# A change to a kernel

A Trainium2 kernel in Tile for eight cores. Each change is traced through the code before it is run; then its result is given, and at the end why.

## The inputs

From the reference program:

~~~python
kernel_name = 'mk_macaron_d1_jaxref_r4_77d11f'
_drawn_inputs = setup_float32
def setup_float32(seed: int=0):
    np.random.seed(seed)
    _w = jnp.asarray
    def _L0_attn_setup():
        import jax, jax.numpy as jnp
        import numpy as np
        D_MODEL = 512
        N_HEAD = 16
        HEAD_DIM = D_MODEL // N_HEAD
        SCALE = 1.0 / HEAD_DIM ** 0.5
        key = jax.random.key(0)
        kx, kq, kk, kv, ko = jax.random.split(key, 5)
        std = 1.0 / np.sqrt(D_MODEL)
        return {'x': jax.random.normal(kx, (2, 512, D_MODEL), dtype=jnp.float32), 'w_q': jax.random.normal(kq, (D_MODEL, D_MODEL), dtype=jnp.float32) * std, 'w_k': jax.random.normal(kk, (D_MODEL, D_MODEL), dtype=jnp.float32) * std, 'w_v': jax.random.normal(kv, (D_MODEL, D_MODEL), dtype=jnp.float32) * std, 'w_o': jax.random.normal(ko, (D_MODEL, D_MODEL), dtype=jnp.float32) * std}
    _L0_attn_in = _L0_attn_setup()
    def _L0_ffn_setup():
        import jax, jax.numpy as jnp
        import numpy as np
        @jax.custom_vjp
        def ste_sign(x):
            return jnp.sign(x)
        def _ste_fwd(x):
            return (jnp.sign(x), None)
        def _ste_bwd(_, g):
            return (g,)
        ste_sign.defvjp(_ste_fwd, _ste_bwd)
        D_MODEL = 512
        D_HIDDEN = 2048
        key = jax.random.key(0)
        k_x, k_up, k_dn = jax.random.split(key, 3)
        x = jax.random.normal(k_x, (2, 512, D_MODEL), dtype=jnp.float32)
        up_weight = jax.random.normal(k_up, (D_HIDDEN, D_MODEL), dtype=jnp.float32) * 0.02
        down_weight = jax.random.normal(k_dn, (D_MODEL, D_HIDDEN), dtype=jnp.float32) * 0.02
        up_scale = jnp.ones((D_HIDDEN,), dtype=jnp.float32)
        down_scale = jnp.ones((D_MODEL,), dtype=jnp.float32)
        output_scale = jnp.ones((1,), dtype=jnp.float32)
        return {'x': x, 'up_weight': up_weight, 'down_weight': down_weight, 'up_scale': up_scale, 'down_scale': down_scale, 'output_scale': output_scale}
    _L0_ffn_in = _L0_ffn_setup()
    _d = {'L0_attn_x': _L0_attn_in['x'], 'L0_attn_w_q': _L0_attn_in['w_q'], 'L0_attn_w_k': _L0_attn_in['w_k'], 'L0_attn_w_v': _L0_attn_in['w_v'], 'L0_attn_w_o': _L0_attn_in['w_o'], 'L0_ffn_up_weight': _L0_ffn_in['up_weight'], 'L0_ffn_down_weight': _L0_ffn_in['down_weight'], 'L0_ffn_up_scale': _L0_ffn_in['up_scale'], 'L0_ffn_down_scale': _L0_ffn_in['down_scale'], 'L0_ffn_output_scale': _L0_ffn_in['output_scale']}
    _x0 = _d['L0_attn_x']
    _d['L0_attn_x'] = jax.random.normal(jax.random.fold_in(jax.random.key(0), 1), (2, 2048, 512), dtype=_x0.dtype)
    del _x0
    return _d
def setup_float32(seed=0):
    import zlib
    import numpy as np
    out = dict(_drawn_inputs(seed))
    spreads = {'L0_ffn_up_scale': (1.0, 0.2), 'L0_ffn_down_scale': (1.0, 0.2)}
    factors = {'L0_attn_w_q': 8.0, 'L0_attn_w_k': 8.0, 'L0_attn_w_v': 8.0, 'L0_attn_w_o': 8.0}
    for name, (base, spread) in spreads.items():
        noise = np.random.default_rng([zlib.crc32(name.encode()), seed]).standard_normal(out[name].shape)
        drawn = base * np.exp(spread * noise) if base else spread * noise
        out[name] = jnp.asarray(drawn.astype(out[name].dtype))
    for name, factor in factors.items():
        out[name] = (out[name] * factor).astype(out[name].dtype)
    return out
def setup_inputs():
    return {k: jnp.asarray(v).astype(jnp.bfloat16) for k, v in setup_float32(0).items()}
~~~

## The kernel

This version passes the check below.

~~~python
import numpy as np
from concourse import mybir
import concourse.bass as bass
from concourse.masks import make_identity
BF = mybir.dt.bfloat16
F32 = mybir.dt.float32
ALU = mybir.AluOpType
ACTF = mybir.ActivationFunctionType
AX = mybir.AxisListType
RG = [list(range(8))]
EPS = 1e-5
ONE2 = float(np.array([0x3F803F80], dtype=np.uint32).view(np.float32)[0])
def input_shard_spec():
    a = ("core_a", "core_b", "hbm")
    return {
        "L0_attn_x": (None, a, None),
        "L0_ffn_up_weight": (a, None),
        "L0_ffn_up_scale": (a,),
        "L0_ffn_down_weight": (None, a),
        "L0_attn_w_q": (a, None),
        "L0_attn_w_k": (a, None),
        "L0_attn_w_v": (a, None),
        "L0_attn_w_o": (None, a),
    }
def kernel(tc, ins, outs):
    nc = tc.nc
    out = outs[0]
    x_d = ins["L0_attn_x"]
    with (
        tc.sbuf_pool(name="const", bufs=1) as cst,
        tc.sbuf_pool(name="wnat", bufs=1) as wnat,
        tc.sbuf_pool(name="act", bufs=2) as act,
        tc.sbuf_pool(name="work", bufs=3) as wk,
        tc.sbuf_pool(name="big", bufs=1) as big,
        tc.psum_pool(name="pu", bufs=3) as pu,
        tc.psum_pool(name="ppv", bufs=1) as ppv,
        tc.psum_pool(name="pm", bufs=1) as pm,
    ):
        nc.scalar.preload_act_table_set("natural_log_exp_and_others")
        xt = [cst.tile([128, 2, 512], BF, name=f"xt{b}") for b in range(2)]
        usc_n = wnat.tile([32, 128], BF, name="usc_n")
        os_sb = cst.tile([128, 1], BF, name="os_sb")
        wu = wnat.tile([128, 2, 512], BF, name="wu")
        wd = wnat.tile([128, 4, 256], BF, name="wd")
        wqk = wnat.tile([128, 512], BF, name="wqk")
        wv = wnat.tile([64, 512], BF, name="wv")
        wo = wnat.tile([128, 4, 64], BF, name="wo")
        nc.sync.dma_start(out=wu[:], in_=ins["L0_ffn_up_weight"].rearrange("(a p) d -> p a d", p=128))
        nc.scalar.dma_start(out=usc_n[0:2, :], in_=ins["L0_ffn_up_scale"].rearrange("(a p) -> a p", p=128))
        nc.scalar.dma_start(out=usc_n[2:6, :], in_=ins["L0_ffn_down_scale"].rearrange("(a p) -> a p", p=128))
        nc.scalar.dma_start(out=os_sb[:], in_=ins["L0_ffn_output_scale"][:].unsqueeze(0).to_broadcast([128, 1]))
        nc.sync.dma_start(out=xt[0][:], in_=x_d[0].rearrange("(t p) d -> p t d", p=128))
        nc.sync.dma_start(out=wd[:], in_=ins["L0_ffn_down_weight"].rearrange("(a p) h -> p a h", p=128))
        nc.sync.dma_start(out=wqk[0:64], in_=ins["L0_attn_w_q"][:, :])
        nc.sync.dma_start(out=wqk[64:128], in_=ins["L0_attn_w_k"][:, :])
        nc.sync.dma_start(out=wv[:], in_=ins["L0_attn_w_v"][:, :])
        nc.sync.dma_start(out=wo[:], in_=ins["L0_attn_w_o"].rearrange("(a p) e -> p a e", p=128))
        nc.sync.dma_start(out=xt[1][:], in_=x_d[1].rearrange("(t p) d -> p t d", p=128))
        ident = cst.tile([128, 128], BF, name="ident")
        make_identity(nc, ident[:])
        eps = cst.tile([128, 1], F32, name="eps")
        nc.vector.memset(eps[:], EPS)
        ones = cst.tile([128, 32], BF, name="ones")
        nc.vector.memset(ones[:], 1.0)
        qks = cst.tile([128, 1], F32, name="qks")
        nc.vector.memset(qks[0:64], 32.0 ** -0.5)
        nc.vector.memset(qks[64:128], 1.0)
        Gq = [cst.tile([128, 4, 8, 64], BF, name=f"Gq{b}") for b in range(2)]
        Gk = [cst.tile([128, 2048], BF, name=f"Gk{b}") for b in range(2)]
        Vt = [cst.tile([128, 16, 64], BF, name=f"Vt{b}") for b in range(2)]
        for b in range(2):
            for r in (32, 96):
                nc.gpsimd.memset(Gk[b][r:r + 32].bitcast(F32), ONE2)
                nc.gpsimd.memset(Gq[b][r:r + 32].rearrange("p g s t -> p (g s t)").bitcast(F32), 0.0)
        mneg = [cst.tile([128, 4, 128], BF, name=f"mneg{i}") for i in range(2)]
        for m in mneg:
            nc.gpsimd.memset(m[:], 0.0)
        uT = cst.tile([128, 2, 8, 512], BF, name="uT")
        dT = cst.tile([128, 8, 2, 512], BF, name="dT")
        wT = cst.tile([128, 8, 4, 192], BF, name="wT")
        woT = cst.tile([128, 4, 512], BF, name="woT")
        def unit(dtype=F32):
            return pu.tile([128, 1024], F32, name="u") if dtype == F32 else pu.tile([128, 2048], BF, name="u")
        def misc(dtype=F32):
            return pm.tile([128, 512], F32, name="m") if dtype == F32 else pm.tile([128, 1024], BF, name="m")
        sc_ps = misc(BF)
        nc.tensor.transpose(sc_ps[:, 0:6], usc_n[0:6, :], ident[0:6, 0:6])
        scl = cst.tile([128, 6], F32, name="scl")
        nc.vector.tensor_copy(scl[:], sc_ps[:, 0:6])
        osf = cst.tile([128, 1], F32, name="osf")
        nc.vector.tensor_copy(osf[:], os_sb[:])
        nc.vector.tensor_scalar(scl[:, 2:6], scl[:, 2:6], osf[:], 0.5, op0=ALU.mult, op1=ALU.mult)
        def ln_stats(xin):
            st = wk.tile([128, 6], F32, name="st")
            mv = wk.tile([128, 4], F32, name="mv")
            nc.vector.bn_stats(st[:], xin)
            nc.vector.bn_aggr(mv[:, 0:2], st[:])
            nc.scalar.activation(mv[:, 2:3], mv[:, 1:2], ACTF.Ln, bias=eps[:])
            nc.scalar.activation(mv[:, 3:4], mv[:, 2:3], ACTF.Exp, scale=-0.5)
            xn = wk.tile([128, 512], BF, name="xn")
            nc.vector.tensor_scalar(xn[:], xin, mv[:, 0:1], mv[:, 3:4], op0=ALU.subtract, op1=ALU.mult)
            return xn
        def ln_tr(xn, xnT_out, ps):
            for dc in range(4):
                nc.tensor.transpose(ps[:, dc * 128:(dc + 1) * 128], xn[:, dc * 128:(dc + 1) * 128], ident[:])
            nc.scalar.copy(xnT_out, ps[:, 0:512].rearrange("p (c t) -> p c t", c=4))
        def gather(dst, src, pattern, sizes=None):
            with tc.collective(replica_groups=RG, shared_outs=[dst], sems=1) as cc:
                inc = cc.remote_dma_broadcast_einops(dst, src, remote_sem=cc.sems[0], repeat=pattern, sizes=sizes)
                cc.wait_inc(cc.sems[0], inc, acquire=[dst])
        uTs = wnat.tile([128, 2, 512], BF, name="uTs")
        dTs = wnat.tile([128, 2, 512], BF, name="dTs")
        wTs = wnat.tile([128, 4, 192], BF, name="wTs")
        woTs = wnat.tile([64, 512], BF, name="woTs")
        def prep_up():
            nc.scalar.activation(wu[:], wu[:], ACTF.Sign)
            for a in range(2):
                nc.vector.tensor_scalar(wu[:, a, :], wu[:, a, :], scl[:, a:a + 1], None, op0=ALU.mult)
                ps = unit(BF)
                for dc in range(4):
                    nc.tensor.transpose(ps[:, dc * 128:(dc + 1) * 128], wu[:, a, dc * 128:(dc + 1) * 128], ident[:])
                nc.vector.tensor_copy(uTs[:, a, :], ps[:, 0:512])
                gather(uT[:, a], uTs[:, a], "R p f -> S p R f")
        def prep_dn():
            nc.scalar.activation(wd[:], wd[:], ACTF.Sign)
            for a in range(4):
                nc.vector.tensor_scalar(wd[:, a, :], wd[:, a, :], scl[:, 2 + a:3 + a], None, op0=ALU.mult)
            ps = unit(BF)
            for i in range(2):
                for a in range(4):
                    nc.tensor.transpose(ps[:, (i * 4 + a) * 128:(i * 4 + a + 1) * 128], wd[:, a, i * 128:(i + 1) * 128], ident[:])
            nc.vector.tensor_copy(dTs[:], ps[:, 0:1024].rearrange("p (i d) -> p i d", i=2))
            gather(dT[:].rearrange("p r i d -> p r (i d)"), dTs[:].rearrange("p i d -> p (i d)"), "R p f -> S p R f")
        def prep_qkv():
            ps = unit(BF)
            for dc in range(4):
                nc.tensor.transpose(ps[:, dc * 256:dc * 256 + 128], wqk[:, dc * 128:(dc + 1) * 128], ident[:])
                nc.tensor.transpose(ps[:, dc * 256 + 128:dc * 256 + 192], wv[:, dc * 128:(dc + 1) * 128], ident[0:64, 0:64])
            nc.vector.tensor_copy(wTs[:], ps[:, 0:1024].rearrange("p (c e) -> p c e", c=4)[:, :, 0:192])
            gather(wT[:].rearrange("p r c e -> p r (c e)"), wTs[:].rearrange("p c e -> p (c e)"), "R p f -> S p R f")
        def prep_wo():
            ps = unit(BF)
            for oc in range(4):
                nc.tensor.transpose(ps[0:64, oc * 128:(oc + 1) * 128], wo[:, oc, :], ident[:])
            nc.vector.tensor_copy(woTs[:], ps[0:64, 0:512])
            gather(woT[:], woTs[:], "R (j q) f -> S (R q) j f", sizes=dict(j=4))
        def ffn_up(xnT, n, hid, alloc, width):
            per = width // n
            for h0 in range(0, 16, per):
                ps = alloc()
                for i in range(per):
                    a, r = divmod(h0 + i, 8)
                    for dc in range(4):
                        nc.tensor.matmul(ps[:, i * n:(i + 1) * n], uT[:, a, r, dc * 128:(dc + 1) * 128],
                                         xnT[:, dc, :], start=dc == 0, stop=dc == 3)
                nc.scalar.activation(hid[:, h0:h0 + per, :], ps[:, 0:width].rearrange("p (k t) -> p k t", k=per), ACTF.Relu)
                yield width * 4 / 1.95
        def ffn_dn(hid, tsl, res_in, res_out, alloc):
            ps = alloc()
            for hc in range(16):
                a, r = divmod(hc, 8)
                nc.tensor.matmul(ps[:, 0:512], hid[:, hc, tsl], dT[:, r, a, :], start=hc == 0, stop=hc == 15)
                if hc % 4 == 3 and hc < 15:
                    yield 4 * 263
            nc.vector.tensor_tensor(res_out, ps[:, 0:512], res_in, op=ALU.add)
            yield 4 * 263
        x1 = [cst.tile([128, 2, 512], F32, name=f"x1_{b}") for b in range(2)]
        qk_sb = [cst.tile([128, 8, 256], BF, name=f"qk{b}") for b in range(2)]
        v_sb = [cst.tile([128, 2, 512], BF, name=f"v{b}") for b in range(2)]
        def prefix(b, alloc, width):
            xnT = act.tile([128, 4, 256], BF, name="xnT")
            xn = [ln_stats(xt[b][:, tt, :]) for tt in range(2)]
            for tt in range(2):
                ln_tr(xn[tt], xnT[:, :, tt * 128:(tt + 1) * 128], misc(BF))
                yield 264
            hid = big.tile([128, 16, 256], BF, name="hid")
            yield from ffn_up(xnT, 256, hid, alloc, width)
            xn = []
            for tt in range(2):
                yield from ffn_dn(hid, slice(tt * 128, tt * 128 + 128), xt[b][:, tt, :], x1[b][:, tt, :], alloc)
                xn.append(ln_stats(x1[b][:, tt, :]))
            for _ in range(3):
                yield 1000
            xnT2 = act.tile([128, 4, 256], BF, name="xnT")
            for tt in range(2):
                ln_tr(xn[tt], xnT2[:, :, tt * 128:(tt + 1) * 128], misc(BF))
                yield 264
            per = width // 256
            for s0 in range(0, 8, per):
                ps = alloc()
                for i in range(per):
                    for dc in range(4):
                        nc.tensor.matmul(ps[:, i * 256:(i + 1) * 256], wT[:, s0 + i, dc, 0:128], xnT2[:, dc, :],
                                         start=dc == 0, stop=dc == 3)
                nc.scalar.activation(qk_sb[b][:, s0:s0 + per, :],
                                     ps[:, 0:width].rearrange("p (k t) -> p k t", k=per), ACTF.Copy, scale=qks[:])
                yield width * 4 / 1.95
            for tt in range(2):
                ps = alloc()
                for dc in range(4):
                    nc.tensor.matmul(ps[:, 0:512], xnT2[:, dc, tt * 128:(tt + 1) * 128], wT[:, :, dc, 128:192],
                                     start=dc == 0, stop=dc == 3)
                nc.scalar.copy(v_sb[b][:, tt, :], ps[:, 0:512])
                yield 1052
            dsts = [Gq[b][0:32], Gq[b][64:96], Gk[b][0:32], Gk[b][64:96]]
            with tc.collective(replica_groups=RG, shared_outs=dsts + [Vt[b][:]], sems=1) as cc:
                inc = 0
                for n in range(4):
                    o = dsts[n] if n < 2 else dsts[n].rearrange("p (r t) -> p r t", r=8)
                    inc += cc.remote_dma_broadcast_einops(
                        o, qk_sb[b][32 * n:32 * n + 32], remote_sem=cc.sems[0],
                        rearrange="R p S (g t) -> S p g R t" if n < 2 else "R p S t -> S p R t",
                        sizes=dict(g=4) if n < 2 else None)
                inc += cc.remote_dma_broadcast_einops(Vt[b][:], v_sb[b][:], remote_sem=cc.sems[0],
                                                      rearrange="R p t (S e) -> S p (R t) e")
                cc.wait_inc(cc.sems[0], inc, acquire=dsts + [Vt[b][:]])
            yield 0
        mx_of = {}
        def s_unit(b, g, i, kc):
            if (b, g) not in mx_of:
                mx_of[(b, g)] = act.tile([128, 4, 2, 4], F32, name="mx")
            mx = mx_of[(b, g)]
            u = unit()
            for h in range(2):
                nc.tensor.matmul(u[:, h * 512:(h + 1) * 512], Gq[b][64 * h:64 * h + 64, g, 2 * i:2 * i + 2, :],
                                 Gk[b][64 * h:64 * h + 64, kc * 512:(kc + 1) * 512], start=True, stop=True)
            nc.vector.tensor_reduce(mx[:, i, :, kc], u[:].rearrange("p (h k) -> p h k", h=2), axis=AX.X, op=ALU.max)
        def s_fin(b, g):
            mx = mx_of[(b, g)]
            mn = mneg[g % 2]
            nc.vector.tensor_reduce(mn[:, :, 32::64], mx[:], axis=AX.X, op=ALU.max, negate=True)
            ps = misc()
            for i in range(4):
                nc.tensor.matmul(ps[:, i * 128:(i + 1) * 128], mn[:, i, :], ident[:], start=True, stop=True)
            for r in (32, 96):
                nc.scalar.copy(Gq[b][r:r + 32, g, :, :],
                               ps[r:r + 32, :].rearrange("p (s t) -> p s t", s=8))
        def e_unit(b, g, kt):
            u = unit()
            for h in range(2):
                nc.tensor.matmul(u[:, h * 512:(h + 1) * 512], Gk[b][64 * h:64 * h + 64, kt * 128:(kt + 1) * 128],
                                 Gq[b][64 * h:64 * h + 64, g, :, :], start=True, stop=True)
            p = wk.tile([128, 2, 512], BF, name="P", bufs=7)
            nc.scalar.activation(p[:], u[:].rearrange("p (h k) -> p h k", h=2), ACTF.Exp)
            return p
        def pv_unit(b, kt, p, acc):
            for h in range(2):
                nc.tensor.matmul(acc[32 * h:32 * h + 32, :], Vt[b][:, kt, 32 * h:32 * h + 32], p[:, h, :],
                                 start=kt == 0, stop=kt == 15)
            for h in range(2):
                nc.tensor.matmul(acc[64 + 32 * h:96 + 32 * h, :], ones[:], p[:, h, :], start=kt == 0, stop=kt == 15)
        aT = {}
        def norm_send(b, g, acc):
            rl = wk.tile([64, 512], F32, name="rl")
            ri = wk.tile([64, 512], F32, name="ri")
            nc.scalar.activation(rl[:], acc[64:128, :], ACTF.Ln)
            nc.scalar.activation(ri[:], rl[:], ACTF.Exp, scale=-1.0)
            at = wk.tile([64, 512], BF, name="at")
            nc.vector.tensor_tensor(at[:], acc[0:64, :], ri[:], op=ALU.mult)
            if g % 2 == 0:
                aT[(b, g // 2)] = cst.tile([128, 4, 128], BF, name=f"aT{b}{g // 2}")
            dst = aT[(b, g // 2)][:, :, g % 2 * 64:g % 2 * 64 + 64]
            with tc.collective(replica_groups=RG, shared_outs=[dst], sems=1) as cc:
                inc = cc.remote_dma_broadcast_einops(dst, at[:], remote_sem=cc.sems[0],
                                                     rearrange="R (j q) (S t) -> S (R q) j t", sizes=dict(j=4, S=8))
                cc.wait_inc(cc.sems[0], inc, acquire=[dst])
        def post(b, tt):
            for _ in range(3):
                yield 1000
            ps = misc()
            a = aT[(b, tt)]
            for j in range(4):
                nc.tensor.matmul(ps[:], a[:, j, :], woT[:, j, :], start=j == 0, stop=j == 3)
            x2 = act.tile([128, 512], F32, name="x2")
            nc.vector.tensor_tensor(x2[:], ps[:], x1[b][:, tt, :], op=ALU.add)
            xn = ln_stats(x2[:])
            yield 1052
            for _ in range(3):
                yield 1000
            xnT = act.tile([128, 4, 128], BF, name="xnT3")
            ln_tr(xn, xnT[:], misc(BF))
            yield 264
            hid = act.tile([128, 16, 128], BF, name="hid3")
            yield from ffn_up(xnT, 128, hid, misc, 512)
            o = act.tile([128, 512], BF, name="o")
            yield from ffn_dn(hid, slice(0, 128), x2[:], o[:], misc)
            ev = big.tile([128, 8, 512], BF, name="ev", bufs=2)
            gather(ev[:], o[:], "R p f -> S p R f")
            nc.sync.dma_start(out=out[b].rearrange("(r t p) d -> t p r d", r=8, t=2)[tt], in_=ev[:])
            yield 0
        prep_up()
        prep_dn()
        prep_qkv()
        for _ in prefix(0, unit, 1024):
            pass
        prep_wo()
        groups = [(b, g) for b in range(2) for g in range(4)]
        fillers = []
        p1 = prefix(1, misc, 512)
        fillers.append(p1)
        def fill(ns):
            while ns > 0 and fillers:
                try:
                    ns -= next(fillers[0])
                except StopIteration:
                    fillers.pop(0)
        with tc.manual_schedule(engines={mybir.EngineType.PE}):
            for k in range(16):
                s_unit(0, 0, k // 4, k % 4)
                if k >= 4:
                    fill(800)
            s_fin(0, 0)
            pend = []
            BLK = 2
            for n, (b, g) in enumerate(groups):
                acc = ppv.tile([128, 512], F32, name="acc")
                nxt = groups[n + 1] if n + 1 < len(groups) else None
                if nxt == (1, 0):
                    while p1 in fillers:
                        fill(1)
                prev = []
                for s in range(16):
                    if nxt is not None:
                        s_unit(nxt[0], nxt[1], s // 4, s % 4)
                    prev.append((s, e_unit(b, g, s)))
                    if s % BLK == BLK - 1:
                        while len(prev) > 1:
                            kt, p = prev.pop(0)
                            pv_unit(b, kt, p, acc)
                    if s % 2 == 1:
                        fill(1000)
                while prev:
                    kt, p = prev.pop(0)
                    pv_unit(b, kt, p, acc)
                if nxt is not None:
                    s_fin(*nxt)
                norm_send(b, g, acc)
                if g % 2 == 1:
                    fillers.append(post(b, g // 2))
            while fillers:
                fill(1)
~~~

## The check

Each version is built for the chip and then run in the instruction-level simulator with its race detector on. The run must end, and the outputs must be finite and agree with the reference within bounds. A version can fail by a data race, a semaphore race, a deadlock, NaN or inf, wrong values, a read of memory that it has not written, or a refusal by the build. The simulator fills memory that was never written with NaN and refuses most reads of bytes that still belong to an earlier tile. Tile gives a tile its slot at its first write; tiles of one tag take their slots in the order in which the code first writes them, while other ready work may be reordered; a deadlock over slots is found when the kernel is built.

## Change 1, to the kernel above

~~~diff
--- before.py
+++ after.py
@@ -1,3 +1,4 @@
+import itertools
 import numpy as np
 from concourse import mybir
 import concourse.bass as bass
@@ -32,11 +33,11 @@
         tc.sbuf_pool(name="act", bufs=2) as act,
         tc.sbuf_pool(name="work", bufs=3) as wk,
         tc.sbuf_pool(name="big", bufs=1) as big,
-        tc.psum_pool(name="pu", bufs=3) as pu,
+        tc.psum_pool(name="psa", bufs=3) as psa,
+        tc.psum_pool(name="pea", bufs=3) as pea,
         tc.psum_pool(name="ppv", bufs=1) as ppv,
         tc.psum_pool(name="pm", bufs=1) as pm,
     ):
-        nc.scalar.preload_act_table_set("natural_log_exp_and_others")
         xt = [cst.tile([128, 2, 512], BF, name=f"xt{b}") for b in range(2)]
         usc_n = wnat.tile([32, 128], BF, name="usc_n")
         os_sb = cst.tile([128, 1], BF, name="os_sb")
@@ -45,11 +46,14 @@
         wqk = wnat.tile([128, 512], BF, name="wqk")
         wv = wnat.tile([64, 512], BF, name="wv")
         wo = wnat.tile([128, 4, 64], BF, name="wo")
-        nc.sync.dma_start(out=wu[:], in_=ins["L0_ffn_up_weight"].rearrange("(a p) d -> p a d", p=128))
+        up_r = ins["L0_ffn_up_weight"].rearrange("(a p) d -> p a d", p=128)
+        nc.sync.dma_start(out=wu[:, 0, :], in_=up_r[:, 0, :])
         nc.scalar.dma_start(out=usc_n[0:2, :], in_=ins["L0_ffn_up_scale"].rearrange("(a p) -> a p", p=128))
+        nc.sync.dma_start(out=wu[:, 1, :], in_=up_r[:, 1, :])
         nc.scalar.dma_start(out=usc_n[2:6, :], in_=ins["L0_ffn_down_scale"].rearrange("(a p) -> a p", p=128))
-        nc.scalar.dma_start(out=os_sb[:], in_=ins["L0_ffn_output_scale"][:].unsqueeze(0).to_broadcast([128, 1]))
         nc.sync.dma_start(out=xt[0][:], in_=x_d[0].rearrange("(t p) d -> p t d", p=128))
+        nc.scalar.preload_act_table_set("natural_log_exp_and_others")
+        nc.sync.dma_start(out=os_sb[:], in_=ins["L0_ffn_output_scale"][:].unsqueeze(0).to_broadcast([128, 1]))
         nc.sync.dma_start(out=wd[:], in_=ins["L0_ffn_down_weight"].rearrange("(a p) h -> p a h", p=128))
         nc.sync.dma_start(out=wqk[0:64], in_=ins["L0_attn_w_q"][:, :])
         nc.sync.dma_start(out=wqk[64:128], in_=ins["L0_attn_w_k"][:, :])
@@ -68,21 +72,32 @@
         Gq = [cst.tile([128, 4, 8, 64], BF, name=f"Gq{b}") for b in range(2)]
         Gk = [cst.tile([128, 2048], BF, name=f"Gk{b}") for b in range(2)]
         Vt = [cst.tile([128, 16, 64], BF, name=f"Vt{b}") for b in range(2)]
-        for b in range(2):
+        mneg = [cst.tile([128, 4, 128], BF, name=f"mneg{i}") for i in range(2)]
+        warm = cst.tile([128, 512], BF, name="warm")
+        nc.vector.memset(warm[:].bitcast(F32), 0.0)
+        def aug_fill(b):
             for r in (32, 96):
+                nc.gpsimd.memset(Gq[b][r:r + 32].rearrange("p g s t -> p (g s t)").bitcast(F32), 0.0)
                 nc.gpsimd.memset(Gk[b][r:r + 32].bitcast(F32), ONE2)
-                nc.gpsimd.memset(Gq[b][r:r + 32].rearrange("p g s t -> p (g s t)").bitcast(F32), 0.0)
-        mneg = [cst.tile([128, 4, 128], BF, name=f"mneg{i}") for i in range(2)]
-        for m in mneg:
-            nc.gpsimd.memset(m[:], 0.0)
+        def warm_up(n):
+            for _ in range(n):
+                ps = misc()
+                nc.tensor.matmul(ps[:], warm[:, 0:128], warm[:], start=True, stop=True)
         uT = cst.tile([128, 2, 8, 512], BF, name="uT")
         dT = cst.tile([128, 8, 2, 512], BF, name="dT")
         wT = cst.tile([128, 8, 4, 192], BF, name="wT")
         woT = cst.tile([128, 4, 512], BF, name="woT")
-        def unit(dtype=F32):
-            return pu.tile([128, 1024], F32, name="u") if dtype == F32 else pu.tile([128, 2048], BF, name="u")
+        def sbank(dtype=F32):
+            return psa.tile([128, 512], F32, name="s") if dtype == F32 else psa.tile([128, 1024], BF, name="s")
+        def ebank(dtype=F32):
+            return pea.tile([128, 512], F32, name="e") if dtype == F32 else pea.tile([128, 1024], BF, name="e")
         def misc(dtype=F32):
             return pm.tile([128, 512], F32, name="m") if dtype == F32 else pm.tile([128, 1024], BF, name="m")
+        def cycle(*fs):
+            it = itertools.cycle(fs)
+            return lambda dtype=F32: next(it)(dtype)
+        unit = cycle(sbank, ebank)
+        warm_up(10)
         sc_ps = misc(BF)
         nc.tensor.transpose(sc_ps[:, 0:6], usc_n[0:6, :], ident[0:6, 0:6])
         scl = cst.tile([128, 6], F32, name="scl")
@@ -144,8 +159,9 @@
                 nc.tensor.transpose(ps[0:64, oc * 128:(oc + 1) * 128], wo[:, oc, :], ident[:])
             nc.vector.tensor_copy(woTs[:], ps[0:64, 0:512])
             gather(woT[:], woTs[:], "R (j q) f -> S (R q) j f", sizes=dict(j=4))
-        def ffn_up(xnT, n, hid, alloc, width):
-            per = width // n
+        def ffn_up(xnT, n, hid, alloc, both=False):
+            per = 512 // n
+            k = 0
             for h0 in range(0, 16, per):
                 ps = alloc()
                 for i in range(per):
@@ -153,55 +169,69 @@
                     for dc in range(4):
                         nc.tensor.matmul(ps[:, i * n:(i + 1) * n], uT[:, a, r, dc * 128:(dc + 1) * 128],
                                          xnT[:, dc, :], start=dc == 0, stop=dc == 3)
-                nc.scalar.activation(hid[:, h0:h0 + per, :], ps[:, 0:width].rearrange("p (k t) -> p k t", k=per), ACTF.Relu)
-                yield width * 4 / 1.95
-        def ffn_dn(hid, tsl, res_in, res_out, alloc):
+                    if (i + 1) * n == 256:
+                        yield 526
+                src = ps[:].rearrange("p (k t) -> p k t", k=per)
+                if both and k % 2:
+                    nc.vector.tensor_scalar_max(hid[:, h0:h0 + per, :], src, 0.0)
+                else:
+                    nc.scalar.activation(hid[:, h0:h0 + per, :], src, ACTF.Relu)
+                k += 1
+                yield 526
+        def ffn_dn(hid, tsl, res_in, res_out, alloc, cols=slice(0, 512)):
             ps = alloc()
+            n = cols.stop - cols.start
             for hc in range(16):
                 a, r = divmod(hc, 8)
-                nc.tensor.matmul(ps[:, 0:512], hid[:, hc, tsl], dT[:, r, a, :], start=hc == 0, stop=hc == 15)
-                if hc % 4 == 3 and hc < 15:
-                    yield 4 * 263
-            nc.vector.tensor_tensor(res_out, ps[:, 0:512], res_in, op=ALU.add)
-            yield 4 * 263
+                nc.tensor.matmul(ps[:, 0:n], hid[:, hc, tsl], dT[:, r, a, cols], start=hc == 0, stop=hc == 15)
+                if hc % 2 == 1 and hc < 15:
+                    yield n * 1.03
+            nc.vector.tensor_tensor(res_out, ps[:, 0:n], res_in, op=ALU.add)
+            yield n * 1.03
         x1 = [cst.tile([128, 2, 512], F32, name=f"x1_{b}") for b in range(2)]
         qk_sb = [cst.tile([128, 8, 256], BF, name=f"qk{b}") for b in range(2)]
         v_sb = [cst.tile([128, 2, 512], BF, name=f"v{b}") for b in range(2)]
-        def prefix(b, alloc, width):
+        def prefix(b, alloc, both=False):
             xnT = act.tile([128, 4, 256], BF, name="xnT")
             xn = [ln_stats(xt[b][:, tt, :]) for tt in range(2)]
             for tt in range(2):
-                ln_tr(xn[tt], xnT[:, :, tt * 128:(tt + 1) * 128], misc(BF))
+                ln_tr(xn[tt], xnT[:, :, tt * 128:(tt + 1) * 128], alloc(BF))
                 yield 264
-            hid = big.tile([128, 16, 256], BF, name="hid")
-            yield from ffn_up(xnT, 256, hid, alloc, width)
+            hid = big.tile([128, 16, 256], BF, name="hid", bufs=2)
+            yield from ffn_up(xnT, 256, hid, alloc, both)
             xn = []
             for tt in range(2):
                 yield from ffn_dn(hid, slice(tt * 128, tt * 128 + 128), xt[b][:, tt, :], x1[b][:, tt, :], alloc)
                 xn.append(ln_stats(x1[b][:, tt, :]))
-            for _ in range(3):
-                yield 1000
+            yield -3000
             xnT2 = act.tile([128, 4, 256], BF, name="xnT")
             for tt in range(2):
-                ln_tr(xn[tt], xnT2[:, :, tt * 128:(tt + 1) * 128], misc(BF))
+                ln_tr(xn[tt], xnT2[:, :, tt * 128:(tt + 1) * 128], alloc(BF))
                 yield 264
-            per = width // 256
-            for s0 in range(0, 8, per):
+            yield -800
+            for s0 in range(0, 8, 2):
                 ps = alloc()
-                for i in range(per):
+                for i in range(2):
                     for dc in range(4):
                         nc.tensor.matmul(ps[:, i * 256:(i + 1) * 256], wT[:, s0 + i, dc, 0:128], xnT2[:, dc, :],
                                          start=dc == 0, stop=dc == 3)
-                nc.scalar.activation(qk_sb[b][:, s0:s0 + per, :],
-                                     ps[:, 0:width].rearrange("p (k t) -> p k t", k=per), ACTF.Copy, scale=qks[:])
-                yield width * 4 / 1.95
+                    if i == 0:
+                        yield 526
+                src, dst = ps[:].rearrange("p (k t) -> p k t", k=2), qk_sb[b][:, s0:s0 + 2, :]
+                if both and s0 % 4:
+                    nc.vector.tensor_scalar(dst, src, qks[:], None, op0=ALU.mult)
+                else:
+                    nc.scalar.activation(dst, src, ACTF.Copy, scale=qks[:])
+                yield 526
             for tt in range(2):
                 ps = alloc()
                 for dc in range(4):
                     nc.tensor.matmul(ps[:, 0:512], xnT2[:, dc, tt * 128:(tt + 1) * 128], wT[:, :, dc, 128:192],
                                      start=dc == 0, stop=dc == 3)
+                    if dc == 1:
+                        yield 526
                 nc.scalar.copy(v_sb[b][:, tt, :], ps[:, 0:512])
-                yield 1052
+                yield 526
             dsts = [Gq[b][0:32], Gq[b][64:96], Gk[b][0:32], Gk[b][64:96]]
             with tc.collective(replica_groups=RG, shared_outs=dsts + [Vt[b][:]], sems=1) as cc:
                 inc = 0
@@ -220,28 +250,30 @@
             if (b, g) not in mx_of:
                 mx_of[(b, g)] = act.tile([128, 4, 2, 4], F32, name="mx")
             mx = mx_of[(b, g)]
-            u = unit()
-            for h in range(2):
-                nc.tensor.matmul(u[:, h * 512:(h + 1) * 512], Gq[b][64 * h:64 * h + 64, g, 2 * i:2 * i + 2, :],
+            u = [sbank(), sbank()]
+            for h in range(2):
+                nc.tensor.matmul(u[h][:], Gq[b][64 * h:64 * h + 64, g, 2 * i:2 * i + 2, :],
                                  Gk[b][64 * h:64 * h + 64, kc * 512:(kc + 1) * 512], start=True, stop=True)
-            nc.vector.tensor_reduce(mx[:, i, :, kc], u[:].rearrange("p (h k) -> p h k", h=2), axis=AX.X, op=ALU.max)
+            for h in range(2):
+                nc.vector.tensor_reduce(mx[:, i, h, kc:kc + 1], u[h][:], axis=AX.X, op=ALU.max)
         def s_fin(b, g):
             mx = mx_of[(b, g)]
             mn = mneg[g % 2]
             nc.vector.tensor_reduce(mn[:, :, 32::64], mx[:], axis=AX.X, op=ALU.max, negate=True)
-            ps = misc()
+            ps = ebank()
             for i in range(4):
                 nc.tensor.matmul(ps[:, i * 128:(i + 1) * 128], mn[:, i, :], ident[:], start=True, stop=True)
             for r in (32, 96):
                 nc.scalar.copy(Gq[b][r:r + 32, g, :, :],
                                ps[r:r + 32, :].rearrange("p (s t) -> p s t", s=8))
         def e_unit(b, g, kt):
-            u = unit()
-            for h in range(2):
-                nc.tensor.matmul(u[:, h * 512:(h + 1) * 512], Gk[b][64 * h:64 * h + 64, kt * 128:(kt + 1) * 128],
+            u = [ebank(), ebank()]
+            for h in range(2):
+                nc.tensor.matmul(u[h][:], Gk[b][64 * h:64 * h + 64, kt * 128:(kt + 1) * 128],
                                  Gq[b][64 * h:64 * h + 64, g, :, :], start=True, stop=True)
-            p = wk.tile([128, 2, 512], BF, name="P", bufs=7)
-            nc.scalar.activation(p[:], u[:].rearrange("p (h k) -> p h k", h=2), ACTF.Exp)
+            p = wk.tile([128, 2, 512], BF, name="P", bufs=8)
+            for h in range(2):
+                nc.scalar.activation(p[:, h, :], u[h][:], ACTF.Exp)
             return p
         def pv_unit(b, kt, p, acc):
             for h in range(2):
@@ -264,78 +296,137 @@
                 inc = cc.remote_dma_broadcast_einops(dst, at[:], remote_sem=cc.sems[0],
                                                      rearrange="R (j q) (S t) -> S (R q) j t", sizes=dict(j=4, S=8))
                 cc.wait_inc(cc.sems[0], inc, acquire=[dst])
-        def post(b, tt):
-            for _ in range(3):
-                yield 1000
-            ps = misc()
+        def post(b, tt, alloc, last=False):
+            yield -4000
+            ps = alloc()
             a = aT[(b, tt)]
             for j in range(4):
                 nc.tensor.matmul(ps[:], a[:, j, :], woT[:, j, :], start=j == 0, stop=j == 3)
+                if j == 1:
+                    yield 526
             x2 = act.tile([128, 512], F32, name="x2")
             nc.vector.tensor_tensor(x2[:], ps[:], x1[b][:, tt, :], op=ALU.add)
             xn = ln_stats(x2[:])
-            yield 1052
-            for _ in range(3):
-                yield 1000
+            yield 526
+            yield -3500
             xnT = act.tile([128, 4, 128], BF, name="xnT3")
-            ln_tr(xn, xnT[:], misc(BF))
+            ln_tr(xn, xnT[:], alloc(BF))
             yield 264
+            yield -600
             hid = act.tile([128, 16, 128], BF, name="hid3")
-            yield from ffn_up(xnT, 128, hid, misc, 512)
+            yield from ffn_up(xnT, 128, hid, alloc, last)
             o = act.tile([128, 512], BF, name="o")
-            yield from ffn_dn(hid, slice(0, 128), x2[:], o[:], misc)
-            ev = big.tile([128, 8, 512], BF, name="ev", bufs=2)
-            gather(ev[:], o[:], "R p f -> S p R f")
-            nc.sync.dma_start(out=out[b].rearrange("(r t p) d -> t p r d", r=8, t=2)[tt], in_=ev[:])
+            ov = out[b].rearrange("(r t p) d -> t p r d", r=8, t=2)[tt]
+            ev = big.tile([128, 8, 512], BF, name="ev", bufs=1)
+            if last:
+                for c in range(2):
+                    cs = slice(c * 256, c * 256 + 256)
+                    oc = act.tile([128, 256], BF, name=f"oc{c}", bufs=1)
+                    evc = big.tile([128, 8, 256], BF, name=f"evc{c}")
+                    yield from ffn_dn(hid, slice(0, 128), x2[:, cs], oc[:], alloc, cs)
+                    gather(evc[:], oc[:], "R p f -> S p R f")
+                    nc.sync.dma_start(out=ov[:, :, cs], in_=evc[:])
+            else:
+                yield from ffn_dn(hid, slice(0, 128), x2[:], o[:], alloc)
+                gather(ev[:], o[:], "R p f -> S p R f")
+                nc.sync.dma_start(out=ov, in_=ev[:])
             yield 0
-        prep_up()
-        prep_dn()
-        prep_qkv()
-        for _ in prefix(0, unit, 1024):
-            pass
-        prep_wo()
+        NS = 16
+        class Filler:
+            def __init__(self):
+                self.q, self.credit, self.wait = [], 0.0, 0.0
+            def run(self, ns, now=0):
+                self.credit += ns
+                self.wait -= now
+                while self.q and self.credit > 0 and self.wait <= 0:
+                    try:
+                        d = next(self.q[0])
+                    except StopIteration:
+                        self.q.pop(0)
+                        continue
+                    if d < 0:
+                        self.wait = -d
+                    else:
+                        self.credit -= d
+                self.credit = min(self.credit, 0.0) if not self.q or self.wait > 0 else self.credit
+            def drain(self, gen=None):
+                while self.q and (gen is None or gen in self.q):
+                    self.wait = 0
+                    self.run(1, 0)
+        fl = Filler()
         groups = [(b, g) for b in range(2) for g in range(4)]
-        fillers = []
-        p1 = prefix(1, misc, 512)
-        fillers.append(p1)
-        def fill(ns):
-            while ns > 0 and fillers:
-                try:
-                    ns -= next(fillers[0])
-                except StopIteration:
-                    fillers.pop(0)
+        sseq = [(b, g, k) for b, g in groups for k in range(16)]
+        LEAD = 2
+        def s_step(t):
+            if t < len(sseq):
+                b, g, k = sseq[t]
+                s_unit(b, g, k // 4, k % 4)
+                if k == 15:
+                    return b, g
+            return None
         with tc.manual_schedule(engines={mybir.EngineType.PE}):
-            for k in range(16):
-                s_unit(0, 0, k // 4, k % 4)
-                if k >= 4:
-                    fill(800)
-            s_fin(0, 0)
-            pend = []
-            BLK = 2
-            for n, (b, g) in enumerate(groups):
-                acc = ppv.tile([128, 512], F32, name="acc")
-                nxt = groups[n + 1] if n + 1 < len(groups) else None
-                if nxt == (1, 0):
-                    while p1 in fillers:
-                        fill(1)
-                prev = []
-                for s in range(16):
-                    if nxt is not None:
-                        s_unit(nxt[0], nxt[1], s // 4, s % 4)
-                    prev.append((s, e_unit(b, g, s)))
-                    if s % BLK == BLK - 1:
-                        while len(prev) > 1:
-                            kt, p = prev.pop(0)
-                            pv_unit(b, kt, p, acc)
-                    if s % 2 == 1:
-                        fill(1000)
-                while prev:
-                    kt, p = prev.pop(0)
-                    pv_unit(b, kt, p, acc)
-                if nxt is not None:
-                    s_fin(*nxt)
-                norm_send(b, g, acc)
-                if g % 2 == 1:
-                    fillers.append(post(b, g // 2))
-            while fillers:
-                fill(1)
+            prep_up()
+            warm_up(6)
+            prep_dn()
+            prep_qkv()
+            prep_wo()
+            aug_fill(0)
+            for m in mneg:
+                nc.gpsimd.memset(m[:].rearrange("p a b -> p (a b)").bitcast(F32), 0.0)
+            aug_fill(1)
+            extra = [ebank]
+            alt = [0]
+            def falloc(dtype=F32):
+                fs = [misc] + extra
+                alt[0] += 1
+                return fs[alt[0] % len(fs)](dtype)
+            p1 = prefix(1, falloc)
+            fl.q.append(p1)
+            for d in prefix(0, unit, True):
+                if d < 0:
+                    fl.run(-d, 1e9)
+            fl.run(3000, 1e9)
+            fins = []
+            for t in range(16 + LEAD):
+                f = s_step(t)
+                if t == 8:
+                    extra.clear()
+                fl.run(850, 1150)
+                if f:
+                    s_fin(*f)
+            ets = [(n, s) for n in range(8) for s in range(16)]
+            pend, accs = [], {}
+            fin = []
+            def pv_pop(keep):
+                while len(pend) > keep:
+                    n, s, p = pend.pop(0)
+                    b, g = groups[n]
+                    if s == 0:
+                        accs[n] = ppv.tile([128, 512], F32, name="acc")
+                    pv_unit(b, s, p, accs[n])
+                    if s == 15:
+                        norm_send(b, g, accs[n])
+                        if g % 2 == 1:
+                            last = (b, g) == (1, 3)
+                            fl.q.append(post(b, g // 2, falloc, last))
+            for t, (n, s) in enumerate(ets):
+                st = t + 16 + LEAD
+                if st < len(sseq) and sseq[st] == (1, 0, 0):
+                    fl.drain(p1)
+                f = s_step(st)
+                if st == len(sseq):
+                    extra.append(sbank)
+                pend.append((n, s, e_unit(*groups[n], s)))
+                if f:
+                    fin.append(f)
+                if s % 2 == 0:
+                    if s >= 4:
+                        pv_pop(1)
+                    elif s == 2:
+                        pv_pop(3)
+                else:
+                    while fin:
+                        s_fin(*fin.pop(0))
+                    fl.run(700, 2800)
+            pv_pop(0)
+            fl.drain()
~~~

### Trace

1. Inventory of the diff.
   - Pools: `pu` (3 tiles of two banks) becomes `psa` ×3 and `pea` ×3, one bank each.
   - Loads: `wu` arrives in two DMAs, `os_sb` moves to sync, and the table preload moves down.
   - Fills: `aug_fill`, the `mneg` memsets and `warm` are new or moved.
   - Allocation: `warm_up`, `sbank`/`ebank`, and `unit` cycling over both.
   - `ffn_up`, `ffn_dn`, `prefix`: one-bank chunks, more yields, some work moved to VectorE; `hid` bufs=2.
   - `s_unit`, `e_unit`, `s_fin`: two one-bank tiles in place of one two-bank tile; `P` bufs=8.
   - `post`: `alloc`, a `last` split into `oc0/1` and `evc0/1`; `ev` bufs=1.
   - Driver: `Filler`, `sseq` with LEAD=2, `pv_pop`, and the preps inside `manual_schedule`.

2. Space. PSUM is 3+3+1+1 = 8 banks, exactly the eight of a partition. SBUF bytes per partition:
   - const, large tiles: 4096+256+64+8192+8192+4096+2048+1024+16384+16384+12288+4096+8192+8192+4096+4096 = 101696.
   - wnat: 13568.
   - act: 2×10368 + 2×512 = 21760.
   - work: 3×6184 + 8×2048 = 34936.
   - big: 2×8192 + 8192 + 2×4096 = 32768.

   The sum is 204728, plus a few hundred for small tiles and padding. The Trainium skill puts usable SBUF at about 208 KiB, 212992 bytes. Roughly 8 KB remain, so it fits.

3. Shapes in one bank. A BF bank tile is [128,1024]. `prep_dn` fills 8×128 = 1024 columns. `prep_qkv` ends at 3·256+192 = 960 and its copy takes only `[:, :, 0:192]` of each 256, all written. `ln_tr` uses 512. In `ffn_up`, n=256 gives per=2 and n=128 gives per=4, and `ps[:]` is 512 columns in both. The mid yield falls after i=0 or i=1, with that group already closed. Does the next `start` in the same bank spoil the closed half? `first_mm` clears bits, not data, and the closed half gets no further add, so its values stay.

4. New operands. `tensor_scalar_max` and `tensor_scalar` on VectorE read one PSUM tensor and write bf16 to SBUF; `qks` is a [128,1] F32 scalar. `mx[:, i, h, kc:kc+1]` is [128,1] for a reduction of [128,512]. `s_fin` still reduces [128,4,2,4] to `mn[:, :, 32::64]`, [128,4,2]. GpSimd's memsets touch only SBUF. Nothing here breaks an operand rule.

5. Fills before reads. `s_unit` reads 64 rows of `Gq` and `Gk`, of which rows 32–63 and 96–127 come from `aug_fill`. `aug_fill(0)`, the `mneg` memsets and `aug_fill(1)` all precede `prefix(0)` in the code, hence every `s_unit`. `warm` is memset before `warm_up(10)`. The warm results are never read; each `m` tile is released after its own matmul, so ten trips through one slot proceed. `wu` is read whole by the Sign activation, which depends on both DMAs.

6. Interleaving p1 inside prefix 0: `xn`, bufs=3. At `yield -3000`, p0 holds two live tiles, a and b, whose transposes come later in PE order. `fl.run(3000, 1e9)` starts p1, which makes c and d. c takes the third slot. Does d wait for a while PE sits at d's transposes before a's? That would be a cycle. But p1 does `ln_tr(xn[0])` before `ln_tr(xn[1])`, so c's transposes free c's slot before PE needs d. Slots come from a free pool, so d may take c's slot. Tag order a, b, c, d holds.

7. Tag `xnT`, bufs=2: first writes run p0.xnT, p1.xnT, p0.xnT2, p1.xnT2. p0.xnT is finished before -3000, so p0.xnT2 gets its slot; p1.xnT2 comes after p1's own `ffn_up`, so p1.xnT no longer holds its slot. `hid` has one slot for each of p0 and p1.

8. Banks held open across yields. The first run has credit 3000. Two `ln_tr` leave 2472; the first `ffn_up` tile (ebank) leaves 1420, the second (misc) 368, the third opens an ebank and stops at -158. p0 then needs one s and one e tile for `ln_tr`, and two other e slots exist. `run(800)` brings credit to 642, closes that ebank (116) and leaves a misc tile half done at -410. p0's six later allocations use only s and e tiles. After t==8 `extra` is empty; an e tile still open closes at the next run, before `s_fin` at t=15. Only one filler generator is active at a time, so misc with one slot has a single holder.

9. Score order. The first loop does steps 0..17, with `s_fin(0,0)` at t=15. In the main loop st = t+18; step 16(n+1)+15 falls at s=13, odd, so `s_fin` runs there, before `e_unit` of group n+1 at s=0. `s_fin` rewrites rows of group g only, after all sixteen of that group's `s_unit`s. At most two `mx` are live, matching act's bufs=2. `(1,0,0)` is st=64, where `fl.drain(p1)` makes sure that p1's collective has been emitted first.

10. `P` and `acc`. After s=14 one entry remains; then 2 at s=15, 3 at s=0, 4 at s=1, 5 at s=2. `pv_pop(3)` pops s14 and s15 and calls `norm_send`. At s=4 five are pending again, and the next `acc` is first written there, after the old one's readers were issued. Five is below 8. The end is `pv_pop(0)` and then `fl.drain()`.

11. `Filler.drain` resets `wait` and adds 1 credit per pass, so deficits of a few hundred are worked off and the generators end. No endless Python loop is found.

12. `post` last: `x2[:, cs]`, `dT[:, r, a, cs]` and `ps[:, 0:256]` agree; `oc0/1` and `evc0/1` are used once. `o` and `ev` are called but never written there, so by the first-write rule they take no slot. `ev` with bufs=1 makes the next gather wait for the output DMA. `shared_outs=[dst]` carries that release to peers, but the inside of the collective is not printed. The passing code's four posts over two `ev` slots also reused them.

13. Weighing. No certain fault was found. The riskiest new access is p1's second `xn` in a three-slot tag with p0's two tiles pinned; the order of `ln_tr(xn[0])` before `ln_tr(xn[1])`, with free-pool slots, closes it. The remaining doubt is a slot deadlock, so the forecast is a pass.

Verdict before the run: it passes the check (chance of passing: 77 in 100).

### Result

The version passed the check.

## Why change 1 passed

A near version deadlocked:

~~~text
concourse.bass_interp.DeadlockException: Deadlock detected!
Tile m_2097 (needed by I-2098, InstMatmult from kernel.py::265) is waiting for a slot of tag 'm' (without tag= or offset=, a tile's tag is its name) of pool 'pm' (bufs=1); all of that tag's slots are held by m_2057.
If the tiles on a line above must be live at the same time, raise bufs= for their tag or give some of them another tag.
Core 0, ins I-2099, InstMatmult from kernel.py::265 deadlocked waiting for instruction I-2098, InstMatmult from kernel.py::265 to start in instruction I-2099
[cut]
~~~

From that version to this one:

~~~diff
--- before.py
+++ after.py
@@ -261,5 +261,5 @@
             mn = mneg[g % 2]
             nc.vector.tensor_reduce(mn[:, :, 32::64], mx[:], axis=AX.X, op=ALU.max, negate=True)
-            ps = misc()
+            ps = ebank()
             for i in range(4):
                 nc.tensor.matmul(ps[:, i * 128:(i + 1) * 128], mn[:, i, :], ident[:], start=True, stop=True)
@@ -375,5 +375,11 @@
                 nc.gpsimd.memset(m[:].rearrange("p a b -> p (a b)").bitcast(F32), 0.0)
             aug_fill(1)
-            p1 = prefix(1, cycle(misc, ebank))
+            extra = [ebank]
+            alt = [0]
+            def falloc(dtype=F32):
+                fs = [misc] + extra
+                alt[0] += 1
+                return fs[alt[0] % len(fs)](dtype)
+            p1 = prefix(1, falloc)
             fl.q.append(p1)
             for d in prefix(0, unit, True):
@@ -384,4 +390,6 @@
             for t in range(16 + LEAD):
                 f = s_step(t)
+                if t == 8:
+                    extra.clear()
                 fl.run(850, 1150)
                 if f:
@@ -401,6 +409,5 @@
                         if g % 2 == 1:
                             last = (b, g) == (1, 3)
-                            fl.q.append(post(b, g // 2, tail if b == 1 else misc, last))
-            tail = cycle(misc, sbank)
+                            fl.q.append(post(b, g // 2, falloc, last))
             for t, (n, s) in enumerate(ets):
                 st = t + 16 + LEAD
@@ -408,4 +415,6 @@
                     fl.drain(p1)
                 f = s_step(st)
+                if st == len(sseq):
+                    extra.append(sbank)
                 pend.append((n, s, e_unit(*groups[n], s)))
                 if f:
~~~

The place most exposed is a PSUM tile left open by a filler when `s_fin` needs a slot. The new `ffn_up` yields between `i` trips, and `ffn_dn` yields every second `hc`, so a filler can stop with its bank unfinished. PE runs in code order under `tc.manual_schedule`.

In the near version `s_fin` also took `ps = misc()`, from `pm` with bufs=1. The message says so: m_2097, needed by an `InstMatmult` of that loop, waits for the slot held by m_2057. Recounting the fill credits of that version, the holder is the `ffn_dn` tile of `post(0, 0)`: four of its sixteen matmuls have been issued when `s_fin(1, 0)` follows, and the other twelve stand later on PE, behind the matmul that waits.

Here `ps = ebank()` takes `s_fin` out of that tag, so inside the group loops only the fillers use `misc`, and one generator finishes each tile before its next. `extra.clear()` at `t == 8` also keeps later fillers off the `e` slots for good; `extra.append(sbank)` adds only `s` slots, once the last `s_unit` has been issued.

The original kernel had `misc()` in `s_fin` and an `ffn_dn` open across yields. Its fill counts protected it: before `s_fin(0, 0)`, twelve fills take two 264 yields, eight of `ffn_up` and four of `ffn_dn`, ending on a closed tile. The rule, from the message and the code: a tile waiting in a one-slot tag must not precede, on PE, the work that releases the holder.

On a chip. No chip run of this version is shown, and a pass in the simulator leaves that open.

The trace in hindsight. Step 8 decided it: misc "has a single holder", and an open e tile closes before `s_fin`. It did not say that this depends on `s_fin` having left `misc`; step 13 ranked `xn` as riskiest instead. Step 1 is false: it lists "`s_fin`: two one-bank tiles in place of one two-bank tile"; `s_fin` keeps one one-bank tile, changed from `misc()` to `ebank()`. The byte sum 204728, the credits 2472, 1420, 368, -158 and -410, and the pending peak of five recount correctly. Step 12 left the collective's release of `ev` to unprinted code; the pass settles that doubt for the simulator only, and the slot deadlock for the build. No step examined `extra.append(sbank)`, so step 8's "`extra` is empty" holds only until `st == len(sseq)`. Step 8's "closes at the next run" is false for an `ffn_dn` tile, whose eight yields of about 527 outlast one credit of 850; by the credits the `ffn_dn` tile in an `e` slot closes at t=6, so no `e` tile is open at `t == 8`.

To carry over. When filler work gains yields inside an open PSUM tile under a manual PE order, list every other user of that tile's tag that can be issued between the yields. With one slot, any such user on PE deadlocks unless the tile is closed first.
